# A change to a kernel

A Trainium2 kernel in raw Bass. Each change is traced through the code before it is run; then its result is given, and at the end why.

## The inputs

From the reference program:

~~~python
kernel_name = 'mk_seq_preln_d1_jaxref_r8_09df77'
_drawn_inputs = setup_inputs
def setup_inputs(seed: int=0):
    np.random.seed(seed)
    _w = jnp.asarray
    def _L0_attn_setup():
        import jax, jax.numpy as jnp
        import numpy as np
        HIDDEN = 512
        HEADS = 32
        D_K = HIDDEN // HEADS
        key = jax.random.key(seed)
        ks = jax.random.split(key, 5)
        scale = 1.0 / np.sqrt(HIDDEN)
        x = jax.random.normal(ks[0], (2, 256, HIDDEN), dtype=jnp.float32)
        w_q = jax.random.uniform(ks[1], (HIDDEN, HIDDEN), jnp.float32, -scale, scale)
        w_k = jax.random.uniform(ks[2], (HIDDEN, HIDDEN), jnp.float32, -scale, scale)
        w_v = jax.random.uniform(ks[3], (HIDDEN, HIDDEN), jnp.float32, -scale, scale)
        w_o = jax.random.uniform(ks[4], (HIDDEN, HIDDEN), jnp.float32, -scale, scale)
        return {'x': x, 'w_q': w_q, 'w_k': w_k, 'w_v': w_v, 'w_o': w_o}
    _L0_attn_in = _L0_attn_setup()
    def _L0_ffn_setup():
        import jax, jax.numpy as jnp
        import numpy as np
        import math
        SQRT7 = math.sqrt(7.0)
        EPS = 1e-05
        def int4_quant(x):
            beta = jnp.mean(jnp.abs(x), axis=-1, keepdims=True)
            x_q = jnp.clip(jnp.round(x * SQRT7 / (beta + EPS)), -8, 7)
            return x_q * (beta * SQRT7) / SQRT7
        def int8_quant(x):
            gamma = jnp.max(jnp.abs(x), axis=-1, keepdims=True)
            x_q = jnp.clip(jnp.round(x * 127.0 / (gamma + EPS)), -128, 127)
            return x_q * gamma / 127.0
        def bitlinear(x, w, scale):
            w_mean = jnp.mean(jnp.abs(w))
            w_q = jnp.clip(jnp.round(w / (w_mean + EPS)), -1.0, 1.0)
            w_eff = w_q * w_mean * scale
            return jnp.einsum('...i,oi->...o', x, w_eff)
        key = jax.random.key(seed)
        ks = jax.random.split(key, 4)
        H, I = (512, 1376)
        B, S = (2, 256)
        x = jax.random.normal(ks[0], (B, S, H), dtype=jnp.float32)
        w_gate = jax.random.uniform(ks[1], (I, H), jnp.float32, -1.0, 1.0) / np.sqrt(H)
        w_up = jax.random.uniform(ks[2], (I, H), jnp.float32, -1.0, 1.0) / np.sqrt(H)
        w_down = jax.random.uniform(ks[3], (H, I), jnp.float32, -1.0, 1.0) / np.sqrt(I)
        ones = jnp.ones((1,), jnp.float32)
        return {'x': x, 'w_gate': w_gate, 'w_up': w_up, 'w_down': w_down, 's_gate': ones, 's_up': ones, 's_down': ones}
    _L0_ffn_in = _L0_ffn_setup()
    _d = {'L0_attn_x': _L0_attn_in['x'], 'L0_attn_w_q': _L0_attn_in['w_q'], 'L0_attn_w_k': _L0_attn_in['w_k'], 'L0_attn_w_v': _L0_attn_in['w_v'], 'L0_attn_w_o': _L0_attn_in['w_o'], 'L0_ffn_w_gate': _L0_ffn_in['w_gate'], 'L0_ffn_w_up': _L0_ffn_in['w_up'], 'L0_ffn_w_down': _L0_ffn_in['w_down'], 'L0_ffn_s_gate': _L0_ffn_in['s_gate'], 'L0_ffn_s_up': _L0_ffn_in['s_up'], 'L0_ffn_s_down': _L0_ffn_in['s_down']}
    _x0 = _d['L0_attn_x']
    _d['L0_attn_x'] = jax.random.normal(jax.random.fold_in(jax.random.key(seed), 1), (2, 1024, 512), dtype=_x0.dtype)
    del _x0
    return _d
def setup_inputs(seed=0):
    import zlib
    import numpy as np
    out = dict(_drawn_inputs(seed))
    spreads = {}
    factors = {}
    for name, (base, spread) in spreads.items():
        noise = np.random.default_rng([zlib.crc32(name.encode()), seed]).standard_normal(out[name].shape)
        drawn = base * np.exp(spread * noise) if base else spread * noise
        out[name] = jnp.asarray(drawn.astype(out[name].dtype))
    for name, factor in factors.items():
        out[name] = (out[name] * factor).astype(out[name].dtype)
    return out
~~~

## The kernel

This version passes the check below. Parts that the changes do not touch are left out, as marked.

~~~python
from contextlib import ExitStack
import numpy as np
import concourse.bass as bass
from concourse import mybir
ALU = mybir.AluOpType
ACT = mybir.ActivationFunctionType
AX = mybir.AxisListType
F32 = mybir.dt.float32
BF16 = mybir.dt.bfloat16
FP16 = mybir.dt.float16
I32 = mybir.dt.int32
I16 = mybir.dt.int16
P = 128
BATCH, SEQ, HID = 2, 1024, 512
HEADS, DK = 32, 16
INTER = 1376
# ... lines 17 to 24 left out
BT = SEQ // P
KT = HID // P
SH = P // DK
SUPERS = BATCH * HEADS // SH
SPB = HEADS // SH
GH = 4
HALF = 512
KEYT = SEQ // P
STEPS = 4 * KEYT
EARLY_TRANSPOSES = {4: 8, 5: 10, 6: 12, 7: 14}
AHEAD = 16
SIDE = 64
PAIRS = SH // 2
ROWS = 3 * DK
AUG = ROWS + 2
AUX_HIGH, AUX_LOW = 32768.0, 8.0
HALF_RANGE = 32768.0
# ... lines 42 to 49 stand in the diff
WEIGHT_SUMS = (14, 19, 24)
WEIGHT_MEANS = (16, 21, 26)
WEIGHT_ROUNDS = (17, 22, 27)
JOBS = 4 * SUPERS
UNITS = 4 * SUPERS
UNIT_ITEMS = 32
SUP_ITEMS = 4 * UNIT_ITEMS
JOBS_AHEAD = 6
S_BANKS, T_BANK, T_BANKS, AV_BANK, JOB_BANK = 3, 3, 3, 6, 7
# ... lines 59 to 62 left out
CHUNKS = ((0, 512), (512, 512), (1024, INTER - 1024))
NCH = len(CHUNKS)
WCOL = KT * INTER
DCOL = IT * HID
XRING = 8
TAIL = 16
def build(nc, x, wqT, wkT, wvT, woT, wgT, wuT, wdT, s_gate, s_up, s_down, out):
    ctx = ExitStack()
    with ctx:
        def sb(name, shape, dt):
            return ctx.enter_context(nc.sbuf_tensor(name, shape, dt))
        def sem(name):
            return ctx.enter_context(nc.semaphore(name))
        parts_d = nc.dram_tensor("parts_d", [SUPERS, 2, SH, 2, DK, SEQ], FP16, kind="Internal").ap()
        att_d = nc.dram_tensor("att_d", [BATCH, 2 * DK, SH, SPB, SEQ], F32, kind="Internal").ap()
        rden_d = nc.dram_tensor("rden_d", [BATCH, SH, SPB, SEQ], F32, kind="Internal").ap()
        XV = sb("XV", [P, 4, 4096], F32)
        QK = sb("QK", [P, 2, PAIRS, 2, SEQ], FP16)
        PB = sb("PB", [P, 3, GH, HALF], F32)
        spl = sb("spl", [P, 2, 3, HALF], FP16)
        qk32 = sb("qk32", [P, 2, HALF], F32)
        Vg = sb("Vg", [P, 2, KEYT, GH, 32], F32)
        wqk = sb("wqk", [P, 2, 2, KT, HID], FP16)
        wo = sb("wo", [P, KT, HID], F32)
        OS = sb("OS", [P, 2, HALF], F32)
        tg = sb("tg", [P, KT, INTER], BF16)
        tu = sb("tu", [P, KT, INTER], BF16)
        td = sb("td", [P, IT, HID], BF16)
# ... lines 91 to 93 left out
        ones = sb("ones", [P, P], F32)
# ... lines 95 to 103 left out
        nmT = sb("nmT", [2 * GH, 2, HALF], FP16)
# ... lines 105 to 112 left out
        wtot = sb("wtot", [P, 3], F32)
        wmean = sb("wmean", [P, 3], F32)
# ... lines 115 to 130 left out
        def xin(t):
            if t < 4:
                return PB[:, 0, t]
            if t < BT:
                return XV[:, 3, (t - 4) * HID:(t - 3) * HID]
            return XV[:, 2, (t - BT) * HID:(t - BT + 1) * HID]
        xnr = PB[:, 1]
        tern = [tg[:, :, :].rearrange("p k n -> p (k n)"), tu[:, :, :].rearrange("p k n -> p (k n)"),
                td[:, :, :].rearrange("p k n -> p (k n)")]
        QUARTERS = (INTER, INTER, DCOL // 4)
        DQ = DCOL // 4
# ... lines 142 to 147 left out
        num = [XV[:, 1, :].rearrange("p (g t) -> p g t", g=SPB), XV[:, 2, :].rearrange("p (g t) -> p g t", g=SPB)]
        rdn = QK[:, :, :, :, :].rearrange("p s q h t -> p (s q h t)").bitcast(F32).rearrange(
            "p (b g t) -> p b g t", b=BATCH, g=SPB)
        den = qk32[:, :, 0:256]
        xh = XV[:, 0, 0:1024].rearrange("p (s n) -> p s n", s=2)
        att = XV[:, 0, 1024:2048].rearrange("p (s g t) -> p s g t", s=2, g=SPB)
        junk = XV[:, 0, 2048:2560]
        hin = XV[:, 3, 0:2 * INTER].rearrange("p (s n) -> p s n", s=2)
        rel = XV[:, 3, 2 * INTER:2 * INTER + 1024].rearrange("p (s n) -> p s n", s=2)
        xr = wqk[:, :, :, :, :].rearrange("p a b k n -> p (a b k n)").bitcast(F32).rearrange("p (t n) -> p t n", t=XRING)
        outt = PB[:, 1, 0:2]
# ... lines 159 to 161 left out
        xqT = vgb[:, 1024:2048].rearrange("p (s k t) -> p s k t", s=2, k=KT)
        qiT = PB[:, 2].rearrange("p h n -> p (h n)").bitcast(BF16)[:, 0:2 * IT * P].rearrange(
            "p (s k t) -> p s k t", s=2, k=IT)
        wraw = [t[:, :, :].rearrange("p k n -> p (k n)").bitcast(F32)[:, 0:KT * HID].rearrange("p (k n) -> p k n", k=KT)
                for t in (td, tu)] + [wo[:, :, :]]
        wv = PB[:, 2].rearrange("p h n -> p (h n)").bitcast(FP16).rearrange("p (a k n) -> p a k n", a=2, k=KT)
        wpart = [wqk[:, 0], wqk[:, 1], wv]
        xparts = [XV[:, b, :].bitcast(FP16).rearrange("p (a k t) -> p a k t", a=2, k=KT) for b in range(BATCH)]
        crow = OS[0:1, :, :].bitcast(FP16).rearrange("p r n -> p (r n)").rearrange("p (r n) -> p r n", r=2)
        ps = ctx.enter_context(nc.psum_tensor("ps", [P, 8, 512], F32))
        x_in = [sem(f"x_in{r}") for r in range(TILES)]
        s_in, wo_in = sem("s_in"), sem("wo_in")
        raw_in = [[sem(f"raw_in{w}_{h}") for h in range(2)] for w in range(3)]
        consts, ident_ok, id_zero = sem("consts"), sem("ident_ok"), sem("id_zero")
        bn_step, stats, var_ok, rs_ready = sem("bn_step"), sem("stats"), sem("var_ok"), sem("rs_ready")
        xn_ready, xt_psum, xt_copy = sem("xn_ready"), sem("xt_psum"), sem("xt_copy")
        v_psum, v_copy = sem("v_psum"), sem("v_copy")
        w_abs, w_tot, w_psum, w_fac, w_step = sem("w_abs"), sem("w_tot"), sem("w_psum"), sem("w_fac"), sem("w_step")
# ... lines 180 to 185 stand in the diff
        wn_in, wn_sum, wn_psum, wn_tot = [sem(f"wn_in{w}") for w in range(3)], sem("wn_sum"), sem("wn_psum"), sem("wn_tot")
        wn_pow, wn_step, wn_scale, es_ready = sem("wn_pow"), sem("wn_step"), sem("wn_scale"), sem("es_ready")
        w_high, w_low, xl_ready, v_back = sem("w_high"), sem("w_low"), sem("xl_ready"), sem("v_back")
        vg_ready, vg_ones = sem("vg_ready"), sem("vg_ones")
        s_psum, s_used = sem("s_psum"), sem("s_used")
        nm_ready, nm_step, nm_parts = sem("nm_ready"), sem("nm_step"), sem("nm_parts")
        rows_psum, rows_used = sem("rows_psum"), sem("rows_used")
        nm_in = [sem(f"nm_in{r}") for r in range(2)]
        st_psum, probs, av_done = sem("st_psum"), sem("probs"), sem("av_done")
        os_copy, os_out = sem("os_copy"), [sem(f"os_out{r}") for r in range(2)]
        den_in = [sem(f"den_in{b}") for b in range(2)]
        num_in = [sem(f"num_in{b}") for b in range(2)]
        rdn_in = [sem(f"rdn_in{b}") for b in range(2)]
        den_rec, rden_out = sem("den_rec"), sem("rden_out")
        xr_in = [sem(f"xr_in{r}") for r in range(XRING)]
        att_ready, o_psum, x2_ready, f_stats = sem("att_ready"), sem("o_psum"), sem("x2_ready"), sem("f_stats")
        f_bn, f_var, f_rs, xh_ready, x_abs = sem("f_bn"), sem("f_var"), sem("f_rs"), sem("xh_ready"), sem("x_abs")
        q_step, xq_ready, xq_psum, xq_copy = sem("q_step"), sem("xq_ready"), sem("xq_psum"), sem("xq_copy")
        g_psum, u_psum, rel_ready, sq_ready = sem("g_psum"), sem("u_psum"), sem("rel_ready"), sem("sq_ready")
        h_ready, hm_step, hs_ready, y_ready = sem("h_ready"), sem("hm_step"), sem("hs_ready"), sem("y_ready")
        hmx_ready, hw_ready, agu_ready, gu_step, magic_set = (sem("hmx_ready"), sem("hw_ready"), sem("agu_ready"),
                                                              sem("gu_step"), sem("magic_set"))
        qt_psum, qt_copy, d_psum, o_ready = sem("qt_psum"), sem("qt_copy"), sem("d_psum"), sem("o_ready")
        out_done = [sem(f"out_done{r}") for r in range(4)]
        scal_ok, down_zero, waits_carried = sem("scal_ok"), sem("down_zero"), sem("waits_carried")
# ... lines 211 to 214 left out
        def first(n, limit):
            return isinstance(n, int) and n < limit
        def step_items(step):
            found = []
            for j in range(4):
                n = (step + AHEAD) * 4 + j
                found.append((n // SUP_ITEMS, n % SUP_ITEMS // UNIT_ITEMS, n % UNIT_ITEMS))
            return found
# ... lines 223 to 229 stand in the diff
            return tile_place(at - 1, ROWS_AT, 3) + 1
        def rows_bank(at):
            return JOB_BANK if at == 0 else tile_bank_of(rows_place(at))
        def tile_bank_of(place):
            return T_BANK + place % T_BANKS
        def job_of(n):
            return n // 4, 1 - n % 4 // 2, n % 2
        def job_bank(n):
            return AV_BANK + (n + 1) % 2 if n < JOBS_AHEAD else JOB_BANK
        def job_in(unit):
            n = unit + JOBS_AHEAD
            return n if 0 <= unit and n < JOBS else None
        def tile_bank(t):
            return t % 4 if t < BT else 6 + t % 2
        def pe_tile_transpose(pe, t):
            pe.wait_ge(xn_ready, t + 1)
            back = 4 if t < BT else 2
            if t == BT:
                pe.wait_ge(job_copy, JOBS_AHEAD)
            elif t >= back:
                pe.wait_ge(xt_copy, t - back + 1)
                pe.wait_ge(xl_ready, t - back + 1)
            for k in range(KT):
                last = nc.tensor.transpose(ps[:, tile_bank(t), k * P:(k + 1) * P], xnr[:, t % 4, k * P:(k + 1) * P], ident[:])
            last.then_inc(xt_psum, 1)
        PRODUCTS = ((0, 0), (0, 1), (1, 0))
        def pe_tile_values(pe, t, k):
            if k == 0:
                if t == 0:
                    pe.wait_ge(w_low, 3)
                    pe.wait_ge(scal_ok, 1)
                if t in (0, 4, 8, 12):
                    pe.wait_ge(xt_copy, t + 4)
                    pe.wait_ge(xl_ready, t + 4)
                if t >= 2:
                    pe.wait_ge(v_copy, t - 1)
            for m, (a, b) in enumerate(PRODUCTS):
                last = nc.tensor.matmul(ps[:, 4 + t % 2, :], xparts[t // BT][:, a, k, t % BT * P:(t % BT + 1) * P],
# ... lines 268 to 293 stand in the diff
                    pe.wait_ge(xl_ready, 4 + 4 * half)
                    if n >= 2:
                        pe.wait_ge(job_copy, n - 1)
            group = sup % SPB
            last = nc.tensor.matmul(ps[:, job_bank(n), :], wqk[:, qk, a, k, group * P:(group + 1) * P],
# ... lines 299 to 304 stand in the diff
            set_, half = unit // 2, unit % 2
            at = item_at(sup, unit, k)
            if k == 0:
                if unit == 0:
                    pe.wait_ge(k_stack, sup * 64 + 64)
                if unit < 2:
                    pe.wait_ge(q_stack[half], sup * 64 + 64)
# ... lines 312 to 316 left out
            rows = slice(side * SIDE, side * SIDE + ROWS)
            nc.tensor.matmul(ps[:, at % S_BANKS, :],
                             QK[rows, sup % 2, 2 * set_ + p, 0, half * HALF + qt * P:half * HALF + (qt + 1) * P],
                             QK[rows, sup % 2, 2 * set_ + p, 1, kh * HALF:(kh + 1) * HALF],
                             start=True, stop=True).then_inc(s_psum, 1)
        def pe_tile_free(pe, place):
            taken = place - T_BANKS
            if taken < 0:
                return
            at, k = taken // UNIT_TILES, taken % UNIT_TILES
# ... lines 327 to 332 stand in the diff
            pe.wait_ge(nm_parts, unit + 1)
            if unit == 0:
                pe.wait_ge(xt_copy, TILES)
                pe.wait_ge(xl_ready, TILES)
            else:
                pe_tile_free(pe, rows_place(unit))
            dst = ps[0:2 * GH, rows_bank(unit), :].bitcast(FP16)
            for qt in range(4):
                last = nc.tensor.transpose(dst[:, qt * P:(qt + 1) * P],
                                           nmb[:, qt, :, :, :].rearrange("p s a h -> p (s a h)"), identh[:])
            last.then_inc(rows_psum, 1)
# ... lines 344 to 350 stand in the diff
                if sup == 0 and unit == 0:
                    pe.wait_ge(aux_in, 128)
                    pe.wait_ge(v_copy, TILES)
            pe_tile_free(pe, place)
            rows = slice(side * SIDE, side * SIDE + AUG)
            nc.tensor.matmul(ps[:, tile_bank_of(place), :],
                             QK[rows, sup % 2, 2 * set_ + p, 1, kt * P:(kt + 1) * P],
                             QK[rows, sup % 2, 2 * set_ + p, 0, half * HALF:(half + 1) * HALF],
                             start=True, stop=True).then_inc(st_psum, 1)
        def pe_av(pe, sup, step):
            unit, kt = step // KEYT, step % KEYT
            set_, at = unit // 2, sup * 4 + unit
            pe.wait_ge(probs, sup * 4 * STEPS + (4 * step + 4))
            if kt == 0:
# ... lines 365 to 368 left out
            for h in range(GH):
                last = nc.tensor.matmul(ps[32 * h:32 * h + 32, AV_BANK, :], Vg[:, set_, kt, h, :],
                                        PB[:, (sup * STEPS + step) % 3, h, :], start=(kt == 0), stop=(kt == KEYT - 1))
            last.then_inc(av_done, 1)
        def pe_superunit(pe, sup, last):
            for step in range(STEPS):
                at, r = sup * 4 + step // KEYT, step % KEYT
                def score(j):
                    ahead, unit, k = step_items(step)[j]
                    if not (last and ahead):
                        pe_scores(pe, sup + ahead, unit, k)
                def tile(i):
                    pe_scoresT(pe, sup, step, i)
# ... lines 382 to 485 stand in the diff
                for step in range(STEPS - LATE, STEPS):
                    pe_av(pe, sup, step)
        def out_bank(t):
            return t % 2 if t < BT else 0
        def pe_attention_out(pe, t, groups=range(SPB)):
            for g in groups:
                if g == 0:
# ... lines 493 to 496 left out
                    elif t < BT:
# ... lines 498 to 500 left out
                last = nc.tensor.matmul(ps[:, out_bank(t), :], att[:, t % 2, g, :], wo[:, g, :],
                                        start=(g == 0), stop=(g == SPB - 1))
                if g == SPB - 1:
                    last.then_inc(o_psum, 1)
        def pe_xq_transpose(pe, t):
# ... lines 506 to 508 left out
            dst = ps[:, 1, :].bitcast(BF16)
            for k in range(KT):
                last = nc.tensor.transpose(dst[:, k * P:(k + 1) * P], xh16[:, t % 2, k * P:(k + 1) * P], identb[:])
            last.then_inc(xq_psum, 1)
        def pe_gate_up(pe, t, c):
# ... lines 514 to 516 left out
            for w, bank, done, used in ((tg, 2, g_psum, rel_ready), (tu, 4, u_psum, h_ready)):
                if n >= 2:
                    pe.wait_ge(used, n - 1)
                for k in range(KT):
                    last = nc.tensor.matmul(ps[:, bank + n % 2, 0:width], xqT[:, t % 2, k, :],
                                            w[:, k, at:at + width], start=(k == 0), stop=(k == KT - 1))
                last.then_inc(done, 1)
        def pe_inner_transpose(pe, t):
# ... lines 525 to 527 left out
            for k in (8, 9, 10, 0, 1, 2, 3, 4, 5, 6, 7):
                n = P if k < IT - 1 else ILAST
                dst = ps[:, 6, :].bitcast(BF16)[0:n, k * P:(k + 1) * P] if k < 8 else \
                    ps[:, 1, :].bitcast(BF16)[0:n, (k - 4) * P:(k - 3) * P]
                last = nc.tensor.transpose(dst, hin16[:, t % 2, k * P:k * P + n], identb[:])
                if k in (10, 7):
                    last.then_inc(qt_psum, 1)
        def pe_down(pe, t):
# ... lines 536 to 538 left out
            for k in range(IT):
                n = P if k < IT - 1 else ILAST
                last = nc.tensor.matmul(ps[:, 7, :], qiT[0:n, t % 2, k, :], td[0:n, k, :],
                                        start=(k == 0), stop=(k == IT - 1))
            last.then_inc(d_psum, 1)
# ... lines 544 to 546 left out
        def _(pe):
# ... lines 548 to 557 left out
            for n in range(JOBS_AHEAD):
                for m in range(3 * KT):
                    pe_job(pe, n, m)
# ... lines 561 to 564 left out
                if n == 3:
                    pe.wait_ge(s_in, 48)
                    nc.tensor.matmul(ps[:, 4, 0:3], ones[0:1, :], srow[:], start=True, stop=True).then_inc(s_psum3, 1)
# ... lines 568 to 573 left out
            for t in range(TILES):
# ... lines 575 to 577 left out
                for k in range(KT):
# ... lines 579 to 587 left out
            pe.wait_ge(rows_used, UNITS)
# ... lines 589 to 607 left out
        def act_tile_copy(act, t):
            b = t // BT
            act.wait_ge(xt_psum, t + 1)
            nc.scalar.activation(xparts[b][:, 0, :, t % BT * P:(t % BT + 1) * P],
                                 ps[:, tile_bank(t), :].rearrange("p (k t) -> p k t", k=KT), ACT.Copy, scale=X_SCALE)\
                .then_inc(xt_copy, 1)
        def act_value_copy(act, t):
# ... lines 615 to 617 left out
            nc.scalar.activation(XV[:, 3 - t // BT, t % BT * HID:(t % BT + 1) * HID], ps[:, 4 + t % 2, :], ACT.Copy,
                                 scale=vback[:, 1:2])\
                .then_inc(v_copy, 1)
        def act_job(act, n):
            act.wait_ge(job_psum, n + 1)
            if n >= 2:
                act.wait_ge(job_split, n - 1)
            nc.scalar.activation(qk32[:, n % 2, :], ps[:, job_bank(n), :], ACT.Copy,
                                 scale=1.0 / (X_SCALE * W_SCALE)).then_inc(job_copy, 1)
# ... lines 627 to 630 left out
        def act_weights(act, w, c, n):
            act.wait_ge(wn_scale, CHAIN.index(w) + 1)
            act.wait_ge(wn_sum, CHAIN.index(w) + 1)
            nc.scalar.activation(wpart[w][:, 0, :, c:c + n], wraw[w][:, :, c:c + n], ACT.Copy, scale=wscale[:, w:w + 1])\
                .then_inc(w_high, 1)
        def act_abs(act, w, q):
            act.wait_ge(raw_in[w][q // 2], 48 if (w, q // 2) == (2, 1) else 32)
            if w > 0 and q == 0:
                act.wait_ge(w_low, 5)
# ... lines 640 to 644 left out
                act.wait_ge(magic_set, 2)
            act.wait_ge(w_round[w], q + 1)
            nc.scalar.activation(ternq(w, q), raw(w, q), ACT.Sign, bias=magic_neg[:]).then_inc(w_tern[w], 1)
        exp_reg = nc.scalar.alloc_register("exp_reg")
        def act_exp(act, sup, step, i):
            n = sup * 4 * STEPS + 4 * step + i
            at = sup * STEPS + step
# ... lines 652 to 658 stand in the diff
            act.wait_ge(os_out[at % 2], 16 * (at // 2 + 1))
            nc.scalar.activation(OS[:, at % 2, :], ps[:, AV_BANK, :], ACT.Copy).then_inc(os_copy, 1)
        def act_rows(act, at):
            act.wait_ge(rows_psum, at + 1)
            act.wait_ge(nm_in[at % 2], 32 * (at // 2 + 1))
            nc.scalar.activation(nmT[:, at % 2, :], ps[0:2 * GH, rows_bank(at), :].bitcast(FP16)[:, 0:HALF],
                                 ACT.Copy).then_inc(rows_used, 1)
        def act_superunit(act, sup, last):
            for step in range(STEPS):
# ... lines 668 to 678 stand in the diff
                if r in (4, 6):
                    for w in range(3):
                        if at - WEIGHT_SUMS[w] in (0, 1):
                            act_abs(act, w, 2 * (at - WEIGHT_SUMS[w]) + r // 6)
                        if at - WEIGHT_ROUNDS[w] in (0, 1):
                            act_ternary(act, w, 2 * (at - WEIGHT_ROUNDS[w]) + r // 6)
                if last and step in (22, 24):
                    act_abs_x(act, (step - 22) // 2)
            if last:
                act_sums(act, UNITS - 1)
        def act_abs_x(act, t):
# ... lines 690 to 694 left out
            nc.scalar.activation(junk, xh[:, t % 2, :], ACT.Abs, scale=1.0 / HID,
                                 accum_out=bsum[:, t % 4:t % 4 + 1]).then_inc(x_abs, 1)
        def act_xq_copy(act, t):
# ... lines 698 to 700 left out
            nc.scalar.activation(xqT[:, t % 2].rearrange("p k t -> p (k t)"), ps[:, 1, :].bitcast(I16)[:, 0:HID],
                                 ACT.Copy, bias=-INT_BIAS).then_inc(xq_copy, 1)
        def act_gate(act, t, c):
# ... lines 704 to 707 left out
            nc.scalar.activation(rel[:, n % 2, 0:width], ps[:, 2 + n % 2, 0:width], ACT.Relu,
# ... lines 709 to 715 left out
        def act_inner_copy(act, t):
# ... lines 717 to 719 left out
            src = ps[:, 1, :].bitcast(I16)
# ... lines 721 to 725 left out
            nc.scalar.activation(qiT[:, t % 2, 0:8, :].rearrange("p k t -> p (k t)"), ps[:, 6, :].bitcast(I16),
                                 ACT.Copy, bias=-INT_BIAS).then_inc(qt_copy, 1)
        @block.scalar
        def _(act):
# ... lines 730 to 744 left out
            act_weights(act, 2, 0, HID)
# ... lines 746 to 782 left out
        def dve_stats(dve, j):
# ... lines 784 to 786 left out
            for r in range(4):
                last = nc.vector.bn_aggr(bag[:, r, :], bst[:, r, :])
            last.then_inc(stats, 1)
        def dve_normalise(dve, t):
# ... lines 791 to 795 left out
            nc.vector.tensor_scalar(xnr[:, t % 4, :], xin(t), bag[:, t % 4, 0:1], rstd[:, t % 4:t % 4 + 1],
                                    ALU.subtract, ALU.mult).then_inc(xn_ready, 1)
        def dve_tiles(dve, j):
            for r in range(4):
                dve_bn(dve, j * 4 + r)
            dve_stats(dve, j)
            for r in range(4):
                dve_normalise(dve, j * 4 + r)
        def dve_total(dve, w):
            dve.wait_ge(w_abs, 4 * w + 4)
# ... lines 806 to 812 stand in the diff
            nc.vector.tensor_tensor(wfac[:, w:w + 1], scal[:, w:w + 1], wmean[:, w:w + 1], ALU.mult)\
                .then_inc(w_step, 1)
            dve.wait_ge(w_step, 3 * w + 3)
            nc.vector.reciprocal(wrec[:, w:w + 1], wrec[:, w:w + 1]).then_inc(w_fac, 1)
        def dve_total_squares(dve, w):
            c = CHAIN.index(w)
            dve.wait_ge(wn_psum, c + 1)
            nc.vector.tensor_scalar(sqtot[:, w:w + 1], ps[:, NORM_BANK[w], w:w + 1], 1e-30, None, ALU.max).then_inc(wn_tot, 1)
        def dve_scales(dve, w):
            c = CHAIN.index(w)
            own = qkscale[:, w:w + 1]
            dve.wait_ge(wn_pow, c + 1)
            nc.vector.tensor_scalar(own, rnorm[:, w:w + 1], HALF_RANGE / float(np.sqrt(HID)), None, ALU.mult)\
# ... lines 826 to 829 left out
            nc.vector.tensor_scalar(wscale[:, w:w + 1], own, W_SCALE, None, ALU.mult).then_inc(wn_scale, 1)
        def dve_exp_scale(dve):
            nc.vector.tensor_tensor(expscale[:, 0:1], qkscale[:, 0:1], qkscale[:, 1:2], ALU.mult).then_inc(wn_step, 1)
# ... lines 833 to 835 left out
            nc.vector.tensor_scalar(expscale[:, 2:3], expscale[:, 1:2], 1.0 / float(np.sqrt(DK)), None, ALU.mult)\
                .then_inc(es_ready, 1)
        def dve_v_back(dve):
            dve.wait_ge(wn_scale, 3)
            nc.vector.tensor_scalar(vback[:, 0:1], wscale[:, 2:3], X_SCALE, None, ALU.mult).then_inc(wn_step, 1)
            dve.wait_ge(wn_step, 9)
            nc.vector.reciprocal(vback[:, 1:2], vback[:, 0:1]).then_inc(v_back, 1)
        def dve_weights(dve, w, c, n, order):
            dve.wait_ge(w_high, order)
            nc.vector.scalar_tensor_tensor(out=wpart[w][:, 1, :, c:c + n], in0=wraw[w][:, :, c:c + n], scalar=wscale[:, w:w + 1],
                                           in1=wpart[w][:, 0, :, c:c + n], op0=ALU.mult, op1=ALU.subtract).then_inc(w_low, 1)
        def dve_tile_rest(dve, t):
            dve.wait_ge(xt_copy, t + 1)
            high = xparts[t // BT][:, 0, :, t % BT * P:(t % BT + 1) * P]
            nc.vector.scalar_tensor_tensor(out=xparts[t // BT][:, 1, :, t % BT * P:(t % BT + 1) * P],
                                           in0=ps[:, tile_bank(t), :].rearrange("p (k t) -> p k t", k=KT), scalar=X_SCALE,
                                           in1=high, op0=ALU.mult, op1=ALU.subtract).then_inc(xl_ready, 1)
        def dve_max(dve, sup, unit, k):
            qt, p, side, kh = item_of(k)
            idx = qt * 4 + side * 2 + p
# ... lines 856 to 860 left out
            nc.vector.tensor_reduce(mx[:, v % 2, idx, kh:kh + 1], ps[:, at % S_BANKS, :], AX.X, ALU.max).then_inc(s_used, 1)
            if k == UNIT_ITEMS - 1:
                dve.wait_ge(s_used, at + 1)
                if v >= 2:
                    dve.wait_ge(nm_parts, v - 1)
                nc.vector.tensor_reduce(nm[:, v % 2, :], mx[:, v % 2, :, :], AX.X, ALU.max, negate=True).then_inc(nm_ready, 1)
        def dve_superunit(dve, sup, last):
            for step in range(STEPS):
                at, r = sup * 4 + step // KEYT, step % KEYT
# ... lines 870 to 876 stand in the diff
                        dve_max(dve, sup + a, u, k)
                if last and step == 0:
                    dve_reciprocal(dve, 0)
            if last:
                dve_tail(dve)
        def dve_tail(dve):
            nc.vector.tensor_scalar(wfd[:], wfac[:, 2:3], 1.0 / 127.0, None, ALU.mult).then_inc(scal_ok, 1)
            dve.wait_ge(scal_ok, 2)
            nc.vector.tensor_copy(gu[:, 0:2], wfac[:, 0:2]).then_inc(gu_step, 1)
            nc.vector.tensor_scalar(gu[:, 2:3], wfac[:, 1:2], -1.0, None, ALU.mult).then_inc(gu_step, 1)
# ... lines 887 to 901 left out
        def dve_x2(dve, t):
# ... lines 903 to 905 left out
            nc.vector.tensor_tensor(xs, ps[:, out_bank(t), :], xs, ALU.add).then_inc(x2_ready, 1)
# ... lines 907 to 915 left out
        def dve_quant(dve, t):
# ... lines 917 to 920 left out
            nc.vector.tensor_scalar(bq[:, s, 0:1], mean, frstd[:, t:t + 1], Q_EPS, ALU.mult, ALU.add).then_inc(q_step, 1)
# ... lines 922 to 924 left out
            nc.vector.tensor_scalar(agu[:, s, :], gu[:], mean, frstd[:, t:t + 1], ALU.mult, ALU.mult).then_inc(agu_ready, 1)
# ... lines 926 to 928 left out
            nc.vector.tensor_scalar(bq[:, s, 2:3], bq[:, s, 1:2], frstd[:, t:t + 1], SQRT7, ALU.mult, ALU.mult)\
                .then_inc(q_step, 1)
            dve.wait_ge(q_step, n + 3)
            nc.vector.tensor_scalar(xh[:, s, :], xh[:, s, :], bq[:, s, 2:3], MAGIC16, ALU.mult, ALU.add).then_inc(q_step, 1)
# ... lines 933 to 935 left out
        def dve_inner(dve, t, c):
# ... lines 937 to 942 left out
            nc.vector.tensor_tensor(chunk, ps[:, 4 + n % 2, 0:width], rel[:, n % 2, 0:width], ALU.mult).then_inc(h_ready, 1)
# ... lines 944 to 946 left out
        def dve_inner_scale(dve, t):
# ... lines 948 to 955 left out
            nc.vector.tensor_scalar(h[:, 0:1], top, agu[:, s, 2:3], Q_EPS, ALU.mult, ALU.add).then_inc(hm_step, 1)
            nc.vector.tensor_scalar(h[:, 3:4], top, agu[:, s, 2:3], wfd[:, 0:1], ALU.mult, ALU.mult).then_inc(hw_ready, 1)
# ... lines 958 to 960 left out
            nc.vector.tensor_scalar(h[:, 2:3], h[:, 1:2], agu[:, s, 1:2], 127.0, ALU.mult, ALU.mult).then_inc(hs_ready, 1)
        def dve_out(dve, t):
# ... lines 963 to 966 left out
            nc.vector.scalar_tensor_tensor(out=outt[:, t % 2, :], in0=ps[:, 7, :], scalar=hm[:, t % 2, 3:4],
                                           in1=xr[:, t % XRING, :], op0=ALU.mult, op1=ALU.add).then_inc(o_ready, 1)
# ... lines 969 to 971 left out
        def _(dve):
# ... lines 973 to 1007 left out
            dve_weights(dve, 2, 0, HID, 3)
            dve.wait_ge(s_psum3, 1)
            nc.vector.tensor_copy(scal[:], ps[:, 4, 0:3]).then_inc(scal_ok, 1)
# ... lines 1011 to 1047 left out
        def cast(out_, in_):
            return nc.gpsimd.tensor_scalar(out_, in_, 1.0, 0.0, ALU.mult, ALU.add)
        def pool_split_job(pool, n):
            s = n % 2
            own_wait(pool, job_copy, n + 1)
# ... lines 1053 to 1057 left out
        def pool_split_max(pool, sup, unit):
# ... lines 1059 to 1067 left out
            nc.gpsimd.tensor_scalar(high, v, 1.0 / AUX_HIGH, 0.0, ALU.mult, ALU.add).then_inc(nm_step, 1)
            own_wait(pool, nm_step, n + 1)
            nc.gpsimd.tensor_scalar(w, high, AUX_HIGH, 0.0, ALU.mult, ALU.add).then_inc(nm_step, 1)
# ... lines 1071 to 1073 left out
            nc.gpsimd.tensor_scalar(low, w, 1.0 / AUX_LOW, 0.0, ALU.mult, ALU.add).then_inc(nm_parts, 1)
        def pool_values(pool, sup, set_, batch, group):
            if isinstance(batch, int):
                src = XV[:, 3 - batch, :].rearrange("p (k n) -> p k n", k=KEYT)
            else:
                flat = XV[:, 2:4, :].rearrange("p a n -> p (a n)")
                src = flat[:, bass.ds((1 - batch) * 4096, 4096)].rearrange("p (k n) -> p k n", k=KEYT)
            src = src[:, :, bass.ds(group * P + set_ * 64, 64)].rearrange("p k (h d) -> p k h d", h=GH)
            nc.gpsimd.tensor_copy(Vg[:, set_, :, :, 0:DK], src).then_inc(vg_ready, 1)
        def pool_round(pool, w, q):
# ... lines 1084 to 1086 left out
            nc.gpsimd.tensor_scalar(raw(w, q), raw(w, q), wrec[:, w:w + 1], MAGIC, ALU.mult, ALU.add).then_inc(w_round[w], 1)
        def pool_superunit(pool, sup, batch, group, nbatch, ngroup, last):
            for step in range(0, STEPS, KEYT):
                at = sup * 4 + step // KEYT
                if at + 1 < UNITS:
                    pool_split_max(pool, (at + 1) // 4, (at + 1) % 4)
                if job_in(at - 1):
                    pool_split_job(pool, job_in(at - 1))
                if step == 0:
                    own_wait(pool, av_done, sup * STEPS)
                    pool_values(pool, sup, 1, batch, group)
                if step == 2 * KEYT and not last:
# ... lines 1099 to 1107 left out
                if at == WEIGHT_ROUNDS[1] + 2:
                    own_wait(pool, w_tern[1], 4)
                    own_wait(pool, vg_ready, 2 * (at // 4) + 2)
                    nc.gpsimd.memset(XV[ILAST:P, 3, 2 * DQ - HID:2 * DQ], 0.0).then_inc(down_zero, 1)
                    pool.wait_ge(down_zero, 1)
        def pool_att(pool, t):
# ... lines 1114 to 1124 left out
            nc.gpsimd.tensor_tensor(att[:, t % 2, :, :], num[b][:, :, at:at + P], rdn[:, b, :, at:at + P], ALU.mult)\
                .then_inc(att_ready, 1)
        def pool_rstd(pool, t):
            r = t % 4
            own_wait(pool, f_stats, t + 1)
            nc.gpsimd.tensor_scalar(vpe[:, r:r + 1], fbag[:, t, 1:2], LN_EPS, 1.0, ALU.add, ALU.mult).then_inc(f_var, 1)
# ... lines 1131 to 1133 left out
        def _(pool):
# ... lines 1135 to 1140 left out
            g.memset(ones[:], 1.0).then_inc(consts, 1)
# ... lines 1142 to 1145 left out
            def rstds(j):
                own_wait(pool, stats, j + 1)
                if not first(j, 1):
                    own_wait(pool, xn_ready, j * 4)
                g.tensor_scalar(vpe[:], bag[:, :, 1], LN_EPS, 1.0, ALU.add, ALU.mult).then_inc(var_ok, 1)
# ... lines 1151 to 1163 left out
            def norm_root(w):
                own_wait(pool, wn_tot, CHAIN.index(w) + 1)
# ... lines 1166 to 1182 left out
            for sup in range(SUPERS):
                pool_superunit(pool, sup, sup // SPB, sup % SPB, (sup + 1) // SPB, (sup + 1) % SPB, sup == SUPERS - 1)
# ... lines 1185 to 1188 left out
        def sp_parts_out(sp, n):
            sup, qk, half = job_of(n)
            sp.wait_ge(job_split, n + 1)
            for part in range(2):
                dst = parts_d[sup, qk, :, part, :, half * HALF:(half + 1) * HALF]
                sp.dma_start(dst, spl[:, n % 2, part, :]).then_inc(parts_out[n % 2], 16)
        def sp_stack(sp, sup, qk, start, n, landed):
            heads = parts_d[sup, qk].rearrange("(p s) a d t -> s (a d) p t", s=2)
            for side in range(2):
                at = side * SIDE
                high, both = heads[side, 0:DK, :, start:start + n], heads[side, :, :, start:start + n]
                for first_row, src in ((0, high), (DK, both)) if qk == 0 else ((0, both), (2 * DK, high)):
                    rows = src.shape[0]
                    sp.dma_start(QK[at + first_row:at + first_row + rows, sup % 2, :, qk, start:start + n], src)\
# ... lines 1203 to 1209 left out
        def sp_stack_q(sp, sup, half):
            sp.wait_ge(parts_out[half], sup * 64 + 64)
            sp_stack(sp, sup, 0, half * HALF, HALF, q_stack[half])
# ... lines 1213 to 1219 left out
        def sp_max_rows(sp, at):
            sup, unit = at // 4, at % 4
            set_, half = unit // 2, unit % 2
            sp.wait_ge(rows_used, at + 1)
            for side in range(2):
                row = side * SIDE + ROWS
                sp.dma_start(QK[row:row + 2, sup % 2, 2 * set_:2 * set_ + 2, 0, half * HALF:(half + 1) * HALF],
                             nmT[side * GH:(side + 1) * GH, at % 2, :]).then_inc(nm_in[half], 16)
        def sp_sums_out(sp, at):
            unit, batch, group = at % 4, at // 4 // SPB, at // 4 % SPB
            gl, half = unit // 2, unit % 2
# ... lines 1231 to 1274 left out
        def sp_tail_loads(sp):
            sp.wait_ge(job_split, 4 * SUPERS)
            for r in range(2):
                sp.wait_ge(os_out[r], 32 * SPB + 16)
# ... lines 1279 to 1285 left out
        def sp_weight_half(sp, w, h):
            if w == 0:
                if h == 0:
                    sp.wait_ge(job_psum, 4 * SPB)
                else:
                    sp.wait_ge(vg_ready, 2 * SPB)
# ... lines 1292 to 1298 left out
            half = 2 * DQ
# ... lines 1300 to 1303 left out
            if off:
                sp.dma_start(dst[:, 0:HID - off], w[:, k0, off:HID]).then_inc(landed, 16)
# ... lines 1306 to 1310 left out
            if src_k < IT - 1:
                sp.dma_start(dst[:, c:half], w[:, src_k, 0:half - c]).then_inc(landed, 16)
            else:
                sp.dma_start(dst[0:ILAST, c:half], wdT[(IT - 1) * P:, :]).then_inc(landed, 16)
        @block.sync
        def _(sp):
# ... lines 1317 to 1320 left out
            def tiles(j):
# ... lines 1322 to 1381 left out
~~~

## The check

Each version is built for the chip and then run in the instruction-level simulator with its race detector on. The run must end, and the outputs must be finite and agree with the reference within bounds. A version can fail by a data race, a semaphore race, a deadlock, NaN or inf, wrong values, a read of memory that it has not written, or a refusal by the build. The simulator fills memory that was never written with NaN and refuses most reads of bytes that still belong to an earlier tile.

## Change 1, to the kernel above

~~~diff
--- before.py
+++ after.py
@@ -42,8 +42,14 @@
 EXPONENT = 0x7F800000
 IT = (INTER + P - 1) // P
 ILAST = INTER - (IT - 1) * P
-MEAN_BANK = 7
+MEAN_COLUMN = 256
 LATE = 1
+ORDER = ("STtsTAhthshs", "htthsThsAsTshR", "hshthsTsTASth", "hsThtSTsASt",
+         "TtShShhhTShStA", "StShThhtSsTA", "tTTssSAthS", "tSThTShStAs")
+SCORE_SIDES = tuple("Ss".index(c) for c in "".join(ORDER) if c in "Ss")
+TILE_SIDES = tuple(tuple("Tt".index(c) for c in step if c in "Tt") for step in ORDER)
+PIECES_BEFORE = tuple("".join(ORDER[:r]).count("h") for r in range(9))
+HALF_PIECES = 24
 ROWS_AT = 1
 UNIT_TILES = 4 * KEYT + 1
 WEIGHT_LOADS = (13, 18, 23)
@@ -180,6 +186,7 @@
         w_round, w_tern = ([sem(f"{name}{w}") for w in range(3)] for name in ("w_round", "w_tern"))
         s_psum3 = sem("s_psum3")
         job_psum, job_copy, job_split, spl_step = sem("job_psum"), sem("job_copy"), sem("job_split"), sem("spl_step")
+        job_top = sem("job_top")
         parts_out = [sem(f"parts_out{r}") for r in range(2)]
         k_stack, q_stack = sem("k_stack"), [sem(f"q_stack{h}") for h in range(2)]
         aux_set, aux_in = sem("aux_set"), sem("aux_in")
@@ -223,7 +230,12 @@
         def item_at(sup, unit, k):
             return sup * SUP_ITEMS + unit * UNIT_ITEMS + k
         def item_of(k):
-            return k // 8, k // 4 % 2, 1 - k % 2, k // 2 % 2
+            side = SCORE_SIDES[k]
+            c = SCORE_SIDES[:k].count(side)
+            return c // 4, c // 2 % 2, side, c % 2
+        def tile_head(r, i):
+            side = TILE_SIDES[r][i]
+            return 2 * TILE_SIDES[r][:i].count(side) + side
         def tile_place(at, r, i):
             return UNIT_TILES * at + 4 * r + i + (1 if r > ROWS_AT else 0)
         def rows_place(at):
@@ -268,26 +280,28 @@
                                         wv[:, b, k, :], start=(k == 0 and m == 0), stop=(k == KT - 1 and m == 2))
             if k == KT - 1:
                 last.then_inc(v_psum, 1)
+        def mean_at(w):
+            return ps[:, rows_bank(WEIGHT_MEANS[w] + 1), MEAN_COLUMN + w:MEAN_COLUMN + w + 1]
         def pe_mean(pe, w):
             pe.wait_ge(w_tot, w + 1)
-            pe.wait_ge(job_copy, WEIGHT_MEANS[w] + JOBS_AHEAD)
-            nc.tensor.matmul(ps[:, MEAN_BANK, 8 * w:8 * w + 1], ones[:], wtot[:, w:w + 1], start=True, stop=True)\
+            pe_tile_free(pe, rows_place(WEIGHT_MEANS[w] + 1))
+            nc.tensor.matmul(mean_at(w), ones[:], wtot[:, w:w + 1], start=True, stop=True)\
                 .then_inc(w_psum, 1)
         def pe_norm(pe, w):
             pe.wait_ge(wn_sum, CHAIN.index(w) + 1)
             nc.tensor.matmul(ps[:, NORM_BANK[w], w:w + 1], ones[:], sqsum[:, w:w + 1], start=True, stop=True)\
                 .then_inc(wn_psum, 1)
+        def pe_job_free(pe, n):
+            pe.wait_ge(job_copy, n)
+            pe.wait_ge(w_low, 5)
+            if n == JOBS_AHEAD:
+                pe.wait_ge(rows_used, 1)
         def pe_job(pe, n, m):
             sup, qk, half = job_of(n)
             k, (a, b) = m // 3, PRODUCTS[m % 3]
             if m == 0:
                 if n >= JOBS_AHEAD:
-                    pe.wait_ge(job_copy, n)
-                    pe.wait_ge(w_low, 5)
-                    if n == JOBS_AHEAD:
-                        pe.wait_ge(rows_used, 1)
-                    if n - JOBS_AHEAD in WEIGHT_MEANS:
-                        pe.wait_ge(w_step, 3 * WEIGHT_MEANS.index(n - JOBS_AHEAD) + 1)
+                    pe_job_free(pe, n)
                 else:
                     pe.wait_ge(w_low, 2 - qk)
                     pe.wait_ge(xt_copy, 4 + 4 * half)
@@ -299,6 +313,22 @@
                                     xparts[sup // SPB][:, b, k, half * HALF:(half + 1) * HALF],
                                     start=(m == 0), stop=(m == 3 * KT - 1))
             if m == 3 * KT - 1:
+                last.then_inc(job_psum, 1)
+        def pe_half_job(pe, n, m):
+            sup, qk, half = job_of(n)
+            side, c = m // (3 * KT), m % (3 * KT)
+            k, (a, b) = c // 3, PRODUCTS[c % 3]
+            if m == 0:
+                pe_job_free(pe, n)
+            if m == 3 * KT:
+                pe.wait_ge(job_top, n - JOBS_AHEAD + 1)
+            group, rows = sup % SPB, slice(side * SIDE, side * SIDE + SIDE)
+            last = nc.tensor.matmul(ps[:, job_bank(n), :], wqk[rows, qk, a, k, group * P:(group + 1) * P],
+                                    xparts[sup // SPB][rows, b, k, half * HALF:(half + 1) * HALF],
+                                    start=(m == 0), stop=(m == HALF_PIECES - 1))
+            if m == 3 * KT - 1:
+                last.then_inc(job_top, 1)
+            if m == HALF_PIECES - 1:
                 last.then_inc(job_psum, 1)
         def pe_scores(pe, sup, unit, k):
             qt, p, side, kh = item_of(k)
@@ -327,6 +357,8 @@
             rows = 4 * ROWS_AT + 4
             if k == rows and at + 1 < UNITS:
                 pe.wait_ge(rows_used, at + 2)
+                if at in WEIGHT_MEANS:
+                    pe.wait_ge(w_step, 3 * WEIGHT_MEANS.index(at) + 1)
             else:
                 pe.wait_ge(probs, 4 * KEYT * at + k - (1 if k > rows else 0) + 1)
         def pe_max_rows(pe, unit):
@@ -344,7 +376,7 @@
         def pe_scoresT(pe, sup, step, i):
             unit, kt = step // KEYT, step % KEYT
             set_, half = unit // 2, unit % 2
-            side, p = i % 2, i // 2
+            p, side = tile_head(kt, i) // 2, tile_head(kt, i) % 2
             place = tile_place(sup * 4 + unit, kt, i)
             if kt == 0 and i == 0:
                 pe.wait_ge(nm_in[half], sup * 64 + 32 * (set_ + 2))
@@ -382,104 +414,31 @@
                 def values():
                     if at * KEYT + r >= LATE:
                         pe_av(pe, (at * KEYT + r - LATE) // STEPS, (at * KEYT + r - LATE) % STEPS)
-                def pieces(first, end):
+                def piece(m):
                     if job_in(at):
-                        for m in range(first, end):
-                            pe_job(pe, job_in(at), m)
+                        pe_half_job(pe, job_in(at), m)
                 def rows():
                     if at + 1 < UNITS:
                         pe_max_rows(pe, at + 1)
                 def means():
                     if at in WEIGHT_MEANS:
                         pe_mean(pe, WEIGHT_MEANS.index(at))
-                if r == 0:
-                    tile(0)
-                    tile(1)
-                    score(0)
-                    tile(2)
-                    score(1)
-                    score(2)
-                    values()
-                    score(3)
-                    tile(3)
-                    means()
-                elif r == 1:
-                    score(0)
-                    tile(0)
-                    pieces(0, 1)
-                    tile(1)
-                    score(1)
-                    values()
-                    score(2)
-                    tile(2)
-                    tile(3)
-                    score(3)
-                    rows()
-                elif r == 2:
-                    pieces(1, 3)
-                    score(0)
-                    tile(0)
-                    tile(1)
-                    score(1)
-                    pieces(3, 4)
-                    score(2)
-                    tile(2)
-                    tile(3)
-                    score(3)
-                    values()
-                elif r == 3:
-                    score(0)
-                    tile(0)
-                    tile(1)
-                    score(1)
-                    score(2)
-                    tile(2)
-                    values()
-                    score(3)
-                    tile(3)
-                elif r == 4:
-                    tile(0)
-                    score(0)
-                    pieces(4, 7)
-                    score(1)
-                    tile(1)
-                    score(2)
-                    tile(2)
-                    score(3)
-                    tile(3)
-                    values()
-                elif r == 5:
-                    tile(0)
-                    score(0)
-                    score(1)
-                    tile(1)
-                    tile(2)
-                    score(2)
-                    values()
-                    tile(3)
-                    score(3)
-                elif r == 6:
-                    score(0)
-                    tile(0)
-                    pieces(7, 9)
-                    tile(1)
-                    score(1)
-                    score(2)
-                    tile(2)
-                    values()
-                    tile(3)
-                    score(3)
-                elif r == 7:
-                    score(0)
-                    tile(0)
-                    tile(1)
-                    score(1)
-                    pieces(9, 12)
-                    tile(2)
-                    score(2)
-                    score(3)
-                    tile(3)
-                    values()
+                scores, tiles, halves = 0, 0, PIECES_BEFORE[r]
+                for what in ORDER[r]:
+                    if what in "Ss":
+                        score(scores)
+                        scores += 1
+                    elif what in "Tt":
+                        tile(tiles)
+                        tiles += 1
+                    elif what == "h":
+                        piece(halves)
+                        halves += 1
+                    elif what == "A":
+                        values()
+                    else:
+                        means()
+                        rows()
                 if last and step >= TAIL:
                     pe_attention_out(pe, (step - TAIL) // 2, range(step % 2 * 2, step % 2 * 2 + 2))
             if last:
@@ -652,7 +611,7 @@
             act.wait_ge(st_psum, n + 1)
             if i == 0 and at >= 3:
                 act.wait_ge(av_done, at - 2)
-            nc.scalar.activation(PB[:, at % 3, i, :], ps[:, tile_bank_of(tile_place(sup * 4 + step // KEYT, step % KEYT, i)), :],
+            nc.scalar.activation(PB[:, at % 3, tile_head(step % KEYT, i), :], ps[:, tile_bank_of(tile_place(sup * 4 + step // KEYT, step % KEYT, i)), :],
                                  ACT.Exp, scale=exp_reg).then_inc(probs, 1)
         def act_sums(act, at):
             act.wait_ge(av_done, KEYT * (at + 1))
@@ -668,11 +627,11 @@
                 at, r = sup * 4 + step // KEYT, step % KEYT
                 if r == 0 and job_in(at - 1):
                     act_job(act, job_in(at - 1))
+                if r == 1 and at > 0:
+                    act_sums(act, at - 1)
                 act_exp(act, sup, step, 0)
                 act_exp(act, sup, step, 1)
                 act_exp(act, sup, step, 2)
-                if r == 0 and at > 0:
-                    act_sums(act, at - 1)
                 act_exp(act, sup, step, 3)
                 if r == 1 and at + 1 < UNITS:
                     act_rows(act, at + 1)
@@ -806,7 +765,8 @@
             nc.vector.reduce_sum(wtot[:, w:w + 1], wsum[:, w, :], AX.X).then_inc(w_tot, 1)
         def dve_factor(dve, w):
             dve.wait_ge(w_psum, w + 1)
-            nc.vector.tensor_scalar(wmean[:, w:w + 1], ps[:, MEAN_BANK, 8 * w:8 * w + 1], 1.0 / (INTER * HID), None, ALU.mult)\
+            dve.wait_ge(rows_used, WEIGHT_MEANS[w] + 2)
+            nc.vector.tensor_scalar(wmean[:, w:w + 1], mean_at(w), 1.0 / (INTER * HID), None, ALU.mult)\
                 .then_inc(w_step, 1)
             dve.wait_ge(w_step, 3 * w + 1)
             nc.vector.tensor_scalar(wrec[:, w:w + 1], wmean[:, w:w + 1], Q_EPS, None, ALU.add).then_inc(w_step, 1)
@@ -870,7 +830,7 @@
                 if at in WEIGHT_MEANS:
                     if r == 0:
                         dve_total(dve, WEIGHT_MEANS.index(at))
-                    if r == 1:
+                    if r == 2:
                         dve_factor(dve, WEIGHT_MEANS.index(at))
                 for a, u, k in step_items(step):
                     if not (last and a):
~~~

### Trace

1. The hunks in order.
 - Constants: `MEAN_BANK` becomes `MEAN_COLUMN = 256`. `ORDER`, `SCORE_SIDES`, `TILE_SIDES`, `PIECES_BEFORE` and `HALF_PIECES = 24` are added.
 - A new semaphore `job_top`.
 - `item_of` takes its side from `SCORE_SIDES`, and `tile_head` is new.
 - `mean_at` puts the means at columns 256 to 258 of a rows bank. `pe_mean` waits through `pe_tile_free`. `pe_job_free` is split out of `pe_job`.
 - `pe_half_job` contracts 64 rows at a time and increments `job_top` and `job_psum`.
 - `pe_tile_free` gains a `w_step` wait.
 - `pe_scoresT` and `act_exp` use `tile_head`.
 - The PE step body becomes a walk over `ORDER[r]`.
 - `act_sums` moves from r = 0 to the start of r = 1.
 - `dve_factor` waits on `rows_used` and moves to r = 2.

2. Score letters. Does each step carry four, with 16 of each side in all? Capital S per step is 1, 0, 1, 2, 4, 3, 2, 3, sum 16. Lower s per step is 3, 4, 3, 2, 0, 1, 2, 1, sum 16. `SCORE_SIDES` has 32 entries, equal to `UNIT_ITEMS`. In `item_of`, `c` runs 0 to 15 per side, so qt = c // 4 is 0 to 3, p = c // 2 % 2, kh = c % 2. For k = 0 the side is 0 and c = 0. For k = 31 the side is 1 and c = 15, giving (3, 1, 1, 1). Each (qt, p, side, kh) occurs once, and both kh values of one `mx` cell are filled. This holds.

3. Tile letters. Step 0 is T t T t, step 1 is t t T T, step 2 t T T t, step 3 T t T t, step 4 T t T t, step 5 t T t T, steps 6 and 7 t T T t. Each has two of each side. `tile_head(1, ·)` is 1, 3, 0, 2, a permutation. PE reads pair `p`, side `side` = head 2p + side, ACT writes `PB[:, at % 3, tile_head(...), :]` from the same place, and `pe_av` waits `probs` for all four before reading head h. The orders agree.

4. Means. The rows transposes write `ps[0:2*GH, rows_bank, :].bitcast(FP16)` columns 0 to 511, which is fp32 columns 0 to 255. The mean is at 256 + w, outside them. Could it collide with another engine? `pe_mean` first runs `pe_tile_free` for that place, so the previous reader is finished. It precedes `pe_max_rows` on the same queue, ACT copies only after `rows_psum`, and DVE reads after `rows_used >= at + 2`, which is ACT's completed copy. The next tile in this bank waits `w_step >= 3*index + 1`, DVE's first step. A 2-byte transpose clears written bits but not data, as the Trainium skill states in "PSUM — Partial Sum Buffer", so the mean survives. Closed by those waits.

5. `act_sums(at - 1)` at r = 1 waits `av_done >= KEYT * at`. With LATE = 1 the eighth value product of unit at - 1 is issued in the A of r = 0, which depends on probabilities of the preceding step only. ACT has already issued the exponentials of r = 0. The next unit's first product is in the A of r = 1, and its tiles t, t before A need only r = 0 probabilities. No cycle is formed here.

6. Half jobs: the two sides read SBUF rows 0 to 63 and 64 to 127, so they are different row tiles writing one bank. Is there a PSUM conflict? The Trainium skill's PSUM page says different row tiles may not write one bank at once. Piece 11 increments `job_top` and piece 12 waits `job_top >= n - 5`. For n = 6 that is 1, so the first half has finished. Closed, provided the later pieces follow.

7. Piece count. `pe_half_job` needs m = 0 to 23: `2 * 3 * KT = 24`, with `if m == HALF_PIECES - 1: last.then_inc(job_psum, 1)`. Does ORDER hold 24 letters h? Each step holds four scores, four tiles and one A, so nine other letters, plus R in step 1.
 - Step 0 `STtsTAhthshs`: 12 characters, h = 3.
 - Step 1 `htthsThsAsTshR`: 14 characters, less 10, h = 4.
 - Step 2 `hshthsTsTASth`: 13, h = 4.
 - Step 3 `hsThtSTsASt`: 11, h = 2.
 - Step 4 `TtShShhTShStA`: 13, h = 4.
 - Step 5 `StShThhtSsTA`: 12, h = 3.
 - Step 6 `tTTssSAthS`: 10, h = 1.
 - Step 7 `tSThTShStAs`: 11, h = 2.
 The sum is 3 + 4 + 4 + 2 + 4 + 3 + 1 + 2 = 23.

8. Recount by position: step 0 at 6, 8, 10; step 1 at 0, 3, 6, 12; step 2 at 0, 2, 4, 12; step 3 at 0, 3; step 4 at 3, 5, 6, 9; step 5 at 3, 5, 6; step 6 at 8; step 7 at 3, 6. Again 23. `PIECES_BEFORE` is 0, 3, 7, 11, 13, 17, 20, 21, 23. `halves` starts from it, so the last piece issued in a unit is m = 22. No m = 23 exists, since the next unit restarts at `PIECES_BEFORE[0] = 0`.

9. Consequence. The opening loop runs `pe_job` for n = 0 to 5, so `job_psum` is 6. Unit 0 runs n = 6 with m = 0 to 22: `job_top` becomes 1, `job_psum` stays 6, and no matmul has `stop=True`. In unit 1 at r = 0, ACT calls `act_job(act, job_in(0))`, n = 6, which waits `job_psum >= 7`. Only `pe_job` at m = 11 and `pe_half_job` at m = 23 increment it, and the first is not called beyond n = 5 in any printed line. ACT stops there, before the exponentials of unit 1.

10. PE in unit 1 reaches its first h at r = 0 after five other matmul groups at most. `pe_job_free` for n = 7 waits `job_copy >= 7`, which the stopped ACT would give; the value is 6. Both engines wait for ever, and DVE, GpSimd and SP follow. Could a different fault be met earlier? Unit 0 reads nothing from the incomplete job bank, and steps 2 to 6 found its orders closed.

11. Weighing: the missing 24th piece is certain on every schedule and stops ACT at the start of unit 1. The means and row-tile accesses are ordered by `rows_used`, `w_step` and `job_top`. The forecast is a deadlock on `job_psum`.

Verdict before the run: it deadlocks (chance of passing: 3 in 100).

### Result

The version passed the check. It also gave the right result on a Trainium2 chip.

## Why change 1 passed

A near version failed with a data race:

~~~text
PsumBankConflict: PSUM bank conflict (core 0): DVE READ(ps) and the earlier PE WRITE(ps) both use PSUM bank 5, partitions 0-31, and nothing orders them: the earlier instruction is PE instruction #2416 and engine DVE is only synchronized with PE instructions through #2412.
Prior Instruction I-3943 :  PE Matmult out=[dt.float16@ps_set+5504:[[8192, 8], [1, 128]]] in=[dt.float16@identh_set:[[128, 128], [1, 128]], dt.float16@nmb_set+24:[[32, 128], [1, 8]]] start_tensor_calc=True stop_tensor_calc=True is_transpose=True tile_size=(128, 32) tile_position=(0, 0)  update:S[rows_psum]++1
[cut]
~~~

From that version to this one:

~~~diff
--- before.py
+++ after.py
@@ -766,4 +766,5 @@
         def dve_factor(dve, w):
             dve.wait_ge(w_psum, w + 1)
+            dve.wait_ge(rows_used, WEIGHT_MEANS[w] + 2)
             nc.vector.tensor_scalar(wmean[:, w:w + 1], mean_at(w), 1.0 / (INTER * HID), None, ALU.mult)\
                 .then_inc(w_step, 1)
~~~

The mean shares a bank with the row-maximum transposes. `rows_place(17)` is 33*16 + 8 = 536, so `mean_at` for the first weight lies in bank 3 + 536 % 3 = 5. Column 256 + w avoids the transposes' bytes, but the PSUM page's rule is by bank and quadrant, not by address.

PE issues `means()` and then `rows()`. `w_psum` therefore shows DVE only that the mean matmul is done. The added `dve.wait_ge(rows_used, WEIGHT_MEANS[w] + 2)` lets DVE read only after ACT's copy, which itself follows the four transposes.

The near version lacked exactly that line. Its message has the DVE read against a PE transpose in bank 5, partitions 0-31: #2416, with DVE synchronized only through #2412. That fits the mean matmul followed by four transposes, and offset 5504 is bank 5's start, 5120, plus 384, the fourth. Which weight it was is not named.

Reuse of the bank is held by `pe.wait_ge(w_step, 3 * WEIGHT_MEANS.index(at) + 1)` in `pe_tile_free`.

The half jobs also hold. `ORDER` has 3, 4, 4, 2, 5, 3, 1, 2 letters h, which is 24. The last piece stops the group and increments `job_psum`, and the wait on `job_top` keeps the two row tiles from writing one bank at once.

The trace in hindsight. Step 7 went wrong. It copied step 4 of `ORDER` as `TtShShhTShStA`, 13 characters, where the code prints `"TtShShhhTShStA"`: 14 characters, five h. The sum is 24, equal to `HALF_PIECES`. Step 8 called itself a recount but worked from the same miscopied string; the right `PIECES_BEFORE` is 0, 3, 7, 11, 13, 18, 21, 22, 24. Steps 9 to 11 inherit the error: m = 23 is issued in step 7, `job_psum` reaches 7, and ACT goes on. Spelling out the printed literal afresh would have shown this, and the disagreement with `HALF_PIECES = 24` called for it.

Step 5 has a small slip: three tiles, `t`, `t`, `T`, precede A in r = 1, not two. The third frees place 3, still a tile of r = 0, so its conclusion stands. Step 10 has another: six groups, `STtsTA`, precede the first h of r = 0, not five at most. Step 4 closed the near version's race by the right wait, and step 6 closed the row tiles rightly.

To carry over. When a schedule is encoded in strings, recount each literal from the source whenever a total disagrees with its constant. When a small result is placed in a bank that another group also uses, order its reader against every other engine's access to that bank and quadrant, before or after it, even if the columns are disjoint.
